# A change to a kernel

A Trainium2 kernel in Tile for eight cores. Each change is traced through the code before it is run; then its result is given, and at the end why.

## The inputs

From the reference program:

~~~python
kernel_name = 'mk_decoder_postln_d1_seqx_r8_0d24fe'
~~~

The reference program's inputs, by name, type and shape, before any split over the cores:

~~~text
x: bfloat16 [16, 100, 128]
ctx_1024: bfloat16 [16, 1444, 128]
L0_attn_Wh: bfloat16 [128, 128]
L0_attn_bh: bfloat16 [128]
L0_attn_Wq: bfloat16 [128, 128]
L0_attn_bq: bfloat16 [128]
L0_attn_Wk: bfloat16 [128, 128]
L0_attn_bk: bfloat16 [128]
L0_attn_Wv: bfloat16 [128, 128]
L0_attn_bv: bfloat16 [128]
L0_attn_beta: bfloat16 [128]
L0_attn_ln_w: bfloat16 [128]
L0_attn_ln_b: bfloat16 [128]
L0_attn_Wo: bfloat16 [128, 128]
L0_attn_bo: bfloat16 [128]
L0_xattn_qln_g: bfloat16 [128]
L0_xattn_qln_b: bfloat16 [128]
L0_xattn_kvln_g: bfloat16 [128]
L0_xattn_kvln_b: bfloat16 [128]
L0_xattn_Wq: bfloat16 [128, 128]
L0_xattn_Wk: bfloat16 [128, 128]
L0_xattn_Wv: bfloat16 [128, 128]
L0_xattn_Wg: bfloat16 [128, 128]
L0_xattn_bg: bfloat16 [128]
L0_xattn_Wo: bfloat16 [128, 128]
L0_ffn_Wr: bfloat16 [128, 8]
L0_ffn_Wg: bfloat16 [8, 128, 512]
L0_ffn_Wu: bfloat16 [8, 128, 512]
L0_ffn_Wd: bfloat16 [8, 512, 128]
~~~

## The kernel

This version passes the check below.

~~~python
import math
import numpy as np
import ml_dtypes
import concourse.tile as tile
from concourse import bass, mybir
N_CORES = 8
NB = 2
NQ = 100
C = 128
NH = 16
KEYS = 1444
NT = 11
REM = KEYS - NT * 128
NE = 8
HID = 512
EPS = 1e-5
HALF = 8 * NQ
DEPTH_SCALE = 1.0 / math.sqrt(12)
F32 = mybir.dt.float32
BF16 = mybir.dt.bfloat16
ALU = mybir.AluOpType
ACT = mybir.ActivationFunctionType
C_ID = 0
C_M144 = 128
C_HM = C_M144 + 144
C_END = C_HM + 4
def _consts():
    a = np.zeros((128, C_END), np.float32)
    a[:, C_ID:C_ID + 128] = np.eye(128)
    j = np.arange(128)
    a[:, C_M144:C_M144 + 128] = (j[:, None] % NH) == (j[None, :] % NH)
    a[:, C_M144 + 128:C_M144 + 144] = (j[:, None] % NH) == np.arange(NH)[None, :]
    for i in range(4):
        a[:, C_HM + i] = ((j % 32) // 8) == i
    return a.astype(ml_dtypes.bfloat16)
def input_shard_spec():
    ax = ("core_a", "core_b", "hbm")
    return {"x": (ax, None, None), "ctx_1024": (ax, None, None)}
def kernel(tc, ins, outs):
    nc = tc.nc
    x, ctx, out = ins["x"], ins["ctx_1024"], outs[0]
    V, S, G, T = nc.vector, nc.scalar, nc.gpsimd, nc.tensor
    consts_d = nc.inline_tensor(_consts())
    from contextlib import ExitStack
    with ExitStack() as es:
        cp = es.enter_context(tc.sbuf_pool(name="cp", bufs=1))
        wk = es.enter_context(tc.sbuf_pool(name="wk", bufs=2))
        pp = es.enter_context(tc.sbuf_pool(name="pp", bufs=4))
        ps = es.enter_context(tc.psum_pool(name="ps", bufs=2))
        def row(name):
            return ins[name][:].unsqueeze(0)
        def col(name):
            return ins[name][:].unsqueeze(1)
        xs = cp.tile([NQ, NB, C], BF16, name="xs")
        nc.sync.dma_start(out=xs[:], in_=x[:, :, :].rearrange("b n c -> n b c"))
        cst = cp.tile([128, C_END], BF16, name="cst")
        S.dma_start(out=cst[:], in_=consts_d[:])
        ident = cst[:, C_ID:C_ID + 128]
        m144 = cst[:, C_M144:C_M144 + 144]
        hmask = cst[:, C_HM:C_HM + 4]
        brow = cp.tile([1, 7, 128], BF16, name="brow")
        BK, BQ, BV, BH, BETA, BO, BG = range(7)
        for i, nm in ((BK, "attn_bk"), (BV, "attn_bv"), (BQ, "attn_bq"), (BH, "attn_bh"), (BETA, "attn_beta")):
            G.dma_start(out=brow[:, i, :], in_=row("L0_" + nm))
        wkvh = cp.tile([128, 3, 128], BF16, name="wkvh")
        wq = cp.tile([128, 128], BF16, name="wq")
        xw = cp.tile([128, 5, 128], BF16, name="xw")
        XQ, XK, XV, XG, XO = range(5)
        cx = cp.tile([128, 23, C], BF16, name="cx")
        wo = cp.tile([128, 128], BF16, name="wo")
        lnw_b = cp.tile([NQ, 128], BF16, name="lnw_b")
        lnb_b = cp.tile([NQ, 128], BF16, name="lnb_b")
        lncol = cp.tile([128, 4], BF16, name="lncol")
        def load_ctx(b, t0, n, eng):
            s0 = 12 * b + t0
            eng.dma_start(out=cx[:, s0:s0 + n, :],
                          in_=ctx[b, 128 * t0:128 * (t0 + n), :].rearrange("(p t) d -> p t d", t=n))
        V.memset(cx[:, 11, :], 0.0)
        nc.sync.dma_start(out=wkvh[:, 0, :], in_=ins["L0_attn_Wk"][:, :])
        nc.sync.dma_start(out=wq[:], in_=ins["L0_attn_Wq"][:, :])
        nc.sync.dma_start(out=wkvh[:, 1, :], in_=ins["L0_attn_Wv"][:, :])
        load_ctx(0, 0, 4, nc.sync)
        nc.sync.dma_start(out=wkvh[:, 2, :], in_=ins["L0_attn_Wh"][:, :])
        nc.sync.dma_start(out=xw[:, XK, :], in_=ins["L0_xattn_Wk"][:, :])
        nc.sync.dma_start(out=xw[:, XQ, :], in_=ins["L0_xattn_Wq"][:, :])
        nc.sync.dma_start(out=lnw_b[:], in_=ins["L0_attn_ln_w"][:].partition_broadcast(NQ))
        nc.sync.dma_start(out=lnb_b[:], in_=ins["L0_attn_ln_b"][:].partition_broadcast(NQ))
        nc.sync.dma_start(out=xw[:, XV, :], in_=ins["L0_xattn_Wv"][:, :])
        for i, nm in enumerate(["kvln_g", "kvln_b", "qln_g", "qln_b"]):
            G.dma_start(out=lncol[:, i:i + 1], in_=col("L0_xattn_" + nm))
        G.dma_start(out=brow[:, BO, :], in_=row("L0_attn_bo"))
        G.dma_start(out=brow[:, BG, :], in_=row("L0_xattn_bg"))
        nc.sync.dma_start(out=wo[:], in_=ins["L0_attn_Wo"][:, :])
        load_ctx(0, 4, 7, nc.sync)
        nc.sync.dma_start(out=xw[:, XG, :], in_=ins["L0_xattn_Wg"][:, :])
        nc.sync.dma_start(out=xw[:, XO, :], in_=ins["L0_xattn_Wo"][:, :])
        nc.sync.dma_start(out=cx[0:REM, 11, :], in_=ctx[0, 128 * NT:KEYS, :])
        nc.sync.dma_start(out=cx[64:64 + REM, 11, :], in_=ctx[1, 128 * NT:KEYS, :])
        load_ctx(1, 0, 11, nc.sync)
        wr = cp.tile([128, NE], BF16, name="wr")
        nc.sync.dma_start(out=wr[:], in_=ins["L0_ffn_Wr"][:, :])
        wg = cp.tile([128, NE, HID], BF16, name="wg")
        wu = cp.tile([128, NE, HID], BF16, name="wu")
        wd = cp.tile([128, NE, HID], BF16, name="wd")
        for h in range(2):
            e = slice(4 * h, 4 * h + 4)
            nc.sync.dma_start(out=wg[:, e, :], in_=ins["L0_ffn_Wg"][e].rearrange("e c h -> c e h"))
            nc.sync.dma_start(out=wu[:, e, :], in_=ins["L0_ffn_Wu"][e].rearrange("e c h -> c e h"))
            nc.sync.dma_start(out=wd[:, e, :].rearrange("p e (t c) -> p e t c", t=4),
                              in_=ins["L0_ffn_Wd"][e].rearrange("e (p t) c -> p e t c", t=4))
        ones = cp.tile([1, 2 * NQ], BF16, name="ones")
        V.memset(ones[:], 1.0)
        vo = cp.tile([NQ, NB, 144], BF16, name="vo")
        V.memset(vo[:, :, 128:144], 1.0)
        tw = cp.tile([1, 4], F32, name="tw")
        S.activation(tw[:, 0:1], ones[:, 0:1], ACT.Sigmoid)
        vext = cp.tile([128, 24, NH, 9], BF16, name="vext")
        V.memset(vext[:, 0:11, :, 8], 1.0)
        V.memset(vext[:, 12:23, :, 8], 1.0)
        for s_, k0 in ((11, 0), (23, 64)):
            G.memset(vext[:, s_, :, :], 0.0)
            G.memset(vext[k0:k0 + REM, s_, :, 8], 1.0)
        xhT = cp.tile([128, 23, 128], BF16, name="xhT")
        neghalf = cp.tile([128, 4], F32, name="neghalf")
        V.memset(neghalf[:], -0.5)
        epsc = cp.tile([128, 2], F32, name="epsc")
        V.memset(epsc[:, 0:1], EPS)
        V.memset(epsc[:, 1:2], EPS * EPS / (1.0 + EPS))
        Pb = [cp.tile([128, HALF + 28], BF16, name="P%d" % i) for i in range(4)]
        for i in range(4):
            G.memset(Pb[i][:, HALF:HALF + 28], 0.0)
        def psm(nm="mm", shape=(128, 512), dt=F32):
            return ps.tile(list(shape), dt, name=nm, tag="mm", bufs=2)
        def psp(nm="pp", shape=(128, 512), dt=F32):
            return ps.tile(list(shape), dt, name=nm, tag="pp", bufs=1)
        def pss():
            return ps.tile([128, 2, 512], F32, name="ss", tag="ss")
        def bn(src, nm):
            st = wk.tile([NQ, 6], F32, name="st" + nm)
            mv = wk.tile([NQ, 2], F32, name="mv" + nm)
            V.bn_stats(st[:], src)
            V.bn_aggr(mv[:], st[:])
            return mv
        def rsqrt(dst, var, eps):
            p, n = var.shape[0], var.shape[1]
            ve = wk.tile([128, 4], F32, name="ve")
            G.tensor_scalar_add(ve[0:p, 0:n], var, eps)
            G.tensor_tensor(out=dst, in0=ve[0:p, 0:n], in1=neghalf[0:p, 0:n], op=ALU.pow)
        xT = cp.tile([128, NB, NQ], BF16, name="xT")
        ks = cp.tile([NQ, NB, 128], BF16, name="ks")
        qT = cp.tile([128, NB, NQ], BF16, name="qT")
        hw = cp.tile([NQ, NB, 128], F32, name="hw")
        hb = cp.tile([NQ, NB, 128], F32, name="hb")
        hmf = cp.tile([128, 4], F32, name="hmf")
        wkm = cp.tile([128, 4, 128], BF16, name="wkm")
        A = cp.tile([128, 4, 512], BF16, name="A")
        wT = cp.tile([128, 3, 128], BF16, name="wT")
        lnf = cp.tile([128, 4], F32, name="lnf")
        Us = [[cp.tile([128, 400], BF16, name="U%d%d" % (b, g)) for g in range(4)] for b in range(NB)]
        x1s = [cp.tile([NQ, 128], F32, name="x1_%d" % b) for b in range(NB)]
        gates = [cp.tile([NQ, 128], F32, name="gate%d" % b) for b in range(NB)]
        x2s = [cp.tile([NQ, 128], F32, name="x2_%d" % b) for b in range(NB)]
        x2bs = [cp.tile([NQ, 128], BF16, name="x2b_%d" % b) for b in range(NB)]
        x2Ts = [cp.tile([128, NQ], BF16, name="x2T_%d" % b) for b in range(NB)]
        xcs = [cp.tile([128, NE, NQ], BF16, name="xc_%d" % b) for b in range(NB)]
        D = {}
        def phase_a(b):
            xb = xs[:, b, :]
            p2 = psm()
            T.matmul(p2[:, 0:144], lhsT=ks[:, b, :], rhs=vo[:, b, :], start=True, stop=True)
            M = wk.tile([128, 144], BF16, name="M")
            V.tensor_mul(M[:], p2[:, 0:144], m144)
            yield "kv"
            p3 = psm()
            T.matmul(p3[0:NQ, 0:144], lhsT=qT[:, b, :], rhs=M[:], start=True, stop=True)
            yield "num"
            r = wk.tile([NQ, 16], F32, name="rden")
            V.reciprocal(r[:], p3[0:NQ, 128:144])
            at = wk.tile([NQ, 128], F32, name="at")
            V.tensor_mul(at[:].rearrange("p (m h) -> p m h", h=NH),
                         p3[0:NQ, 0:128].rearrange("p (m h) -> p m h", h=NH),
                         r[:].unsqueeze(1).to_broadcast([NQ, 8, NH]))
            mv = bn(at[:], "a")
            rs = wk.tile([NQ, 1], F32, name="rsa")
            rsqrt(rs[:], mv[:, 1:2], EPS)
            yield "stat"
            V.scalar_tensor_tensor(at[:], in0=at[:], scalar=mv[:, 0:1], in1=hw[:, b, :],
                                   op0=ALU.subtract, op1=ALU.mult)
            yield "stt"
            if b:
                weights_c([1, 2])
                yield
            gt = wk.tile([NQ, 128], BF16, name="gt")
            V.scalar_tensor_tensor(gt[:], in0=at[:], scalar=rs[:], in1=hb[:, b, :], op0=ALU.mult, op1=ALU.add)
            yield "gt"
            if b:
                pb = phase_b(0)
                pull(pb)
                yield
                pull(pb, 5)
                yield
                yield
            p4 = psm()
            T.matmul(p4[0:NQ, 0:128], lhsT=ones[:, 0:NQ], rhs=brow[:, BO, :], start=True, stop=False)
            pg = psm("gTp", (128, NQ), BF16)
            T.transpose(pg[:], gt[:], ident[0:NQ, 0:NQ])
            yield "T"
            gT = wk.tile([128, NQ], BF16, name="gT")
            V.tensor_copy(gT[:], pg[:])
            yield "gT"
            if b:
                yield
            T.matmul(p4[0:NQ, 0:128], lhsT=gT[:], rhs=wo[:], start=False, stop=True)
            yield "wo"
            y = wk.tile([NQ, 128], F32, name="ya")
            V.scalar_tensor_tensor(y[:], in0=p4[0:NQ, 0:128], scalar=0.0, in1=xb, op0=ALU.max, op1=ALU.add)
            mv = bn(y[:], "b")
            r2 = wk.tile([NQ, 2], F32, name="r2")
            rsqrt(r2[:, 0:1], mv[:, 1:2], EPS * EPS / (1.0 + EPS))
            rsqrt(r2[:, 1:2], mv[:, 1:2], EPS)
            yield "stat2"
            if b:
                yield
                yield
            z = wk.tile([NQ, 128], BF16, name="z")
            V.tensor_scalar(z[:], y[:], mv[:, 0:1], r2[:, 0:1], op0=ALU.subtract, op1=ALU.mult)
            yield "z"
            if b:
                yield
            pz = psm("zTp", (128, NQ), BF16)
            T.transpose(pz[:], z[:], ident[0:NQ, 0:NQ])
            yield "zT"
            qn = wk.tile([128, NQ], BF16, name="qn")
            V.tensor_scalar(qn[:], pz[:], lnf[:, 2:3], lnf[:, 3:4], op0=ALU.mult, op1=ALU.add)
            D["a", b] = (y, mv, r2, qn)
            yield "qn"
        def make_u(b):
            qn = D["a", b][3]
            ups = []
            for g in range(4):
                up = psm()[:] if g < 2 or b else u2[:, g % 2, :]
                for i in range(4):
                    T.matmul(up[:, NQ * i:NQ * i + NQ], lhsT=A[:, g, 128 * i:128 * i + 128], rhs=qn[:],
                             start=True, stop=True)
                if b == 0 and g % 2 == 0:
                    u2 = pss()
                    S.copy(out=Us[b][g][:], in_=up[:, 0:400])
                else:
                    V.tensor_copy(Us[b][g][:], up[:, 0:400])
                yield
        def phase_b(b):
            y, mv, r2, qn = D["a", b]
            V.tensor_scalar(x1s[b][:], y[:], mv[:, 0:1], r2[:, 1:2], op0=ALU.subtract, op1=ALU.mult)
            p6 = psm()
            T.matmul(p6[0:NQ, 0:128], lhsT=ones[:, 0:NQ], rhs=brow[:, BG, :], start=True, stop=False)
            T.matmul(p6[0:NQ, 0:128], lhsT=qn[:], rhs=wT[:, 1, :], start=False, stop=True)
            yield
            yield
            S.activation(gates[b][:], p6[0:NQ, 0:128], ACT.Tanh, scale=0.5)
            G.tensor_scalar(gates[b][:], gates[b][:], 1.0, 0.5, op0=ALU.add, op1=ALU.mult)
            yield
        groups = {0: (0, 2), 6: (2, 2), 1: (4, 4), 2: (8, 4), 3: (12, 4), 4: (16, 4), 5: (20, 3)}
        def pbn(gi, t):
            t0, n = groups[gi]
            if t == 0:
                D["p", gi] = (wk.tile([128, 4, 6], F32, name="cst6"), wk.tile([128, 4, 2], F32, name="cmv", bufs=3),
                              wk.tile([128, 4], F32, name="crs", bufs=3))
            if t < n:
                V.bn_stats(D["p", gi][0][:, t, :], cx[:, t0 + t, :])
        def paggr(gi):
            t0, n = groups[gi]
            st, mv, rs = D["p", gi]
            for t in range(n):
                V.bn_aggr(mv[:, t, :], st[:, t, :])
            rsqrt(rs[:, 0:n], mv[:, 0:n, 1], EPS)
        def pnorm(gi, half):
            t0, n = groups[gi]
            st, mv, rs = D["p", gi]
            if half == 0:
                D["xh", gi] = wk.tile([128, 4, 128], BF16, name="xh")
            xh = D["xh", gi]
            for t in range(2 * half, min(n, 2 * half + 2)):
                eng = V if gi in (0, 6) else G
                eng.tensor_scalar(xh[:, t, :], cx[:, t0 + t, :], mv[:, t, 0:1], rs[:, t:t + 1],
                                  op0=ALU.subtract, op1=ALU.mult)
        def ptrans(gi):
            t0, n = groups[gi]
            pt = psp("xhTp", (128, 4, 128), BF16)
            for t in range(n):
                T.transpose(pt[:, t, :], D["xh", gi][:, t, :], ident)
                if t == n - 1:
                    V.tensor_scalar(xhT[:, t0:t0 + n, :], pt[:, 0:n, :], lnf[:, 0:1], lnf[:, 1:2],
                                    op0=ALU.mult, op1=ALU.add)
                    if gi == 2:
                        V.memset(xhT[:, 11, REM:64], 0.0)
                        V.memset(xhT[:, 11, 64 + REM:128], 0.0)
                yield
        def vproj(gi):
            t0, n = groups[gi]
            pv = psp()
            for t in range(n):
                T.matmul(pv[:, 128 * t:128 * t + 128], lhsT=xhT[:, t0 + t, :], rhs=wT[:, 0, :], start=True, stop=True)
                if t < n - 1:
                    yield
            m = 3 if gi == 2 else n
            V.tensor_copy(vext[:, t0:t0 + m, :, 0:8],
                          pv[:, 0:128 * m].rearrange("p (t h e) -> p t h e", h=NH, e=8))
            if gi == 2:
                for s_, k0 in ((11, 0), (23, 64)):
                    V.tensor_copy(vext[k0:k0 + REM, s_, :, 0:8],
                                  pv[k0:k0 + REM, 384:512].rearrange("p (h e) -> p h e", e=8))
            yield
        SC = 1.0 / math.sqrt(8.0)
        def score(k, slot, half, parts):
            P = Pb[k % 4]
            sp = pss()
            for g2 in range(2):
                for (b, k0, kn) in parts:
                    T.matmul(sp[k0:k0 + kn, g2, 0:400], lhsT=xhT[:, slot, k0:k0 + kn],
                             rhs=Us[b][2 * half + g2][:], start=True, stop=True, tile_position=(0, k0))
            S.activation(P[:, 0:HALF].rearrange("p (g c) -> p g c", g=2), sp[:, :, 0:400], ACT.Exp, scale=SC)
        def apply(k, slot, half, parts):
            P = Pb[k % 4]
            for (b, k0, kn) in parts:
                vs = 23 if k0 else slot
                for h in range(8):
                    hh = 8 * half + h
                    T.matmul(acc[:, b, 9 * hh:9 * hh + 9], lhsT=P[:, NQ * h:NQ * h + 128],
                             rhs=vext[:, vs, hh, :], start=(k == 0 and h == 0),
                             stop=(slot == (11 if b == 0 else 22)), skip_group_check=True)
        def layernorm(y, dsts):
            mv = bn(y, "c")
            rs = wk.tile([NQ, 1], F32, name="rsc")
            rsqrt(rs[:], mv[:, 1:2], EPS)
            yield 2
            for d in dsts:
                V.tensor_scalar(d, y, mv[:, 0:1], rs[:], op0=ALU.subtract, op1=ALU.mult)
        def post_attn(b):
            t9 = acc[0:NQ, b, :].rearrange("q (h e) -> q h e", e=9)
            r = wk.tile([NQ, NH], F32, name="rx")
            V.reciprocal(r[:], t9[:, :, 8])
            yg = wk.tile([NQ, NH, 8], F32, name="yg")
            V.tensor_mul(yg[:], t9[:, :, 0:8], r[:].unsqueeze(2).to_broadcast([NQ, NH, 8]))
            yb = wk.tile([NQ, 128], BF16, name="yb")
            V.tensor_mul(yb[:], yg[:].rearrange("q h e -> q (h e)"), gates[b][:])
            yield 1
            py = psm("yTp", (128, NQ), BF16)
            T.transpose(py[:], yb[:], ident[0:NQ, 0:NQ])
            yield 0
            yT = wk.tile([128, NQ], BF16, name="yT")
            V.tensor_copy(yT[:], py[:])
            yield 1
            po = psm()
            T.matmul(po[0:NQ, 0:128], lhsT=yT[:], rhs=wT[:, 2, :], start=True, stop=True)
            yield 0
            y = wk.tile([NQ, 128], F32, name="yx")
            V.tensor_add(y[:], po[0:NQ, 0:128], x1s[b][:])
            yield from layernorm(y[:], [x2bs[b][:], x2s[b][:]])
            yield 1
        def route(b):
            px = psm("x2Tp", (128, NQ), BF16)
            T.transpose(px[:], x2bs[b][:], ident[0:NQ, 0:NQ])
            yield 0
            V.tensor_copy(x2Ts[b][:], px[:])
            yield 1
            pr = psm()
            T.matmul(pr[0:NQ, 0:NE], lhsT=x2Ts[b][:], rhs=wr[:], start=True, stop=True)
            yield 0
            mx = wk.tile([NQ, 8], F32, name="mx")
            V.max(mx[:], pr[0:NQ, 0:NE])
            nm = wk.tile([NQ, 1], F32, name="nmx")
            V.tensor_scalar(nm[:], mx[:, 0:1], mx[:, 1:2], -0.5, op0=ALU.add, op1=ALU.mult)
            mk = wk.tile([NQ, NE], F32, name="mk")
            V.tensor_scalar(mk[:], pr[0:NQ, 0:NE], mx[:, 1:2], 0.5 * DEPTH_SCALE, op0=ALU.is_ge, op1=ALU.mult)
            yield 1
            th = wk.tile([NQ, NE], F32, name="th")
            S.activation(th[:], pr[0:NQ, 0:NE], ACT.Tanh, bias=nm[:])
            yield 1
            cw = wk.tile([NQ, NE], BF16, name="cw")
            V.scalar_tensor_tensor(cw[:], in0=th[:], scalar=1.0, in1=mk[:], op0=ALU.add, op1=ALU.mult)
            dg = wk.tile([NQ, NE, NQ], BF16, name="dg")
            for k in range(2):
                V.tensor_mul(dg[:, 4 * k:4 * k + 4, :], ident[0:NQ, 0:NQ].unsqueeze(1).to_broadcast([NQ, 4, NQ]),
                             cw[:, 4 * k:4 * k + 4].unsqueeze(2).to_broadcast([NQ, 4, NQ]))
                yield 1
                pc = psm()
                T.matmul(pc[:, 0:400], lhsT=x2bs[b][:], rhs=dg[:, 4 * k:4 * k + 4, :].rearrange("q e n -> q (e n)"),
                         start=True, stop=True)
                yield 0
                dst = xcs[b][:, 4 * k:4 * k + 4, :].rearrange("c e n -> c (e n)")
                if b == 1:
                    S.copy(out=dst, in_=pc[:, 0:400])
                else:
                    V.tensor_copy(dst, pc[:, 0:400])
                yield 1
        def lagged(g):
            for lag in g:
                for _ in range((lag or 0) + 1):
                    yield
        mine = [cp.tile([NQ, C], BF16, name="mine%d" % b) for b in range(NB)]
        def ffn(b):
            xT2, xc = x2Ts[b], xcs[b]
            po = psm("facc")
            hs = {}
            def gu(e):
                pgu = pss()
                for t in range(4):
                    T.matmul(pgu[:, 0, NQ * t:NQ * t + NQ], lhsT=wg[:, e, t::4], rhs=xT2[:], start=True, stop=True)
                for t in range(4):
                    T.matmul(pgu[:, 1, NQ * t:NQ * t + NQ], lhsT=wu[:, e, t::4], rhs=xc[:, e, :], start=True, stop=True)
                sg = wk.tile([128, 400], BF16, name="sg")
                S.activation(sg[:], pgu[:, 0, 0:400], ACT.Silu)
                hh = wk.tile([128, 400], BF16, name="hh")
                V.tensor_mul(hh[:], sg[:], pgu[:, 1, 0:400])
                hs[e] = hh
            def down(e):
                for t in range(4):
                    T.matmul(po[0:NQ, 0:128], lhsT=hs[e][:, NQ * t:NQ * t + NQ], rhs=wd[:, e, 128 * t:128 * t + 128],
                             start=(e == 0 and t == 0), stop=(e == NE - 1 and t == 3))
            for e in range(NE):
                gu(e)
                yield
                if e:
                    down(e - 1)
            yield
            down(NE - 1)
            y = wk.tile([NQ, 128], F32, name="yf")
            V.tensor_add(y[:], po[0:NQ, 0:128], x2s[b][:])
            yield from layernorm(y[:], [mine[b][:]])
            yield
        def weights_a():
            for i in range(4):
                S.mul(wkm[:, i, :], xw[:, XK, :], hmf[:, i:i + 1])
        def weights_b():
            for gp in range(2):
                pa = pss()
                for g2 in range(2):
                    g = 2 * gp + g2
                    T.matmul(pa[:, g2, :], lhsT=xw[32 * g:32 * g + 32, XQ, :],
                             rhs=wkm[32 * g:32 * g + 32, :, :].rearrange("p i d -> p (i d)"),
                             start=True, stop=True, tile_position=(32 * g, 0))
                S.copy(out=A[:, 2 * gp:2 * gp + 2, :], in_=pa[:])
        def weights_c(ks_):
            pt = psm("wTp", (128, 3, 128), BF16)
            for k in ks_:
                T.transpose(pt[:, k, :], xw[:, (XV, XG, XO)[k], :], ident)
            S.copy(out=wT[:, ks_[0]:ks_[-1] + 1, :], in_=pt[:, ks_[0]:ks_[-1] + 1, :])
        def pull(g, n=1):
            for _ in range(n):
                if next(g, "end") == "end":
                    return
        def chain(*gs):
            for g in gs:
                yield from g
        man = es.enter_context(tc.manual_schedule())
        V.tensor_copy(hmf[:], hmask)
        ptx = psm("xTp", (128, NB, NQ), BF16)
        for b in range(NB):
            T.transpose(ptx[:, b, :], xs[:, b, :], ident[0:NQ, 0:NQ])
        V.tensor_copy(xT[:], ptx[:])
        pkv = [pss() for b in range(NB)]
        def proj(b, i, wi, rows):
            o = pkv[b][0:NQ, 0 if i < 2 else 1, 128 * (i % 2):128 * (i % 2) + 128]
            T.matmul(o, lhsT=xT[:, b, :], rhs=wkvh[:, wi, :], start=True, stop=False)
            for j, rr in enumerate(rows):
                T.matmul(o, lhsT=ones[:, 0:NQ], rhs=brow[:, rr, :], start=False, stop=(j == len(rows) - 1))
            return o
        ko = proj(0, 0, 0, [BK])
        S.activation(ks[:, 0, :], ko, ACT.Sigmoid)
        vp = psm("vp")
        T.matmul(vp[0:NQ, 0:128], lhsT=xT[:, 0, :], rhs=wkvh[:, 1, :], start=True, stop=False)
        T.matmul(vp[0:NQ, 0:128], lhsT=ones[:, 0:NQ], rhs=brow[:, BV, :], start=False, stop=True)
        V.tensor_copy(vo[:, 0, 0:128], vp[0:NQ, 0:128])
        pq = psm("pq")
        T.matmul(pq[:, 0:200], lhsT=wq[:], rhs=xT[:].rearrange("c b q -> c (b q)"), start=True, stop=False)
        T.matmul(pq[:, 0:200], lhsT=brow[:, BQ, :], rhs=ones[:], start=False, stop=True)
        S.activation(qT[:].rearrange("c b q -> c (b q)"), pq[:, 0:200], ACT.Sigmoid)
        a0 = phase_a(0)
        pull(a0)
        k1 = proj(1, 0, 0, [BK])
        S.activation(ks[:, 1, :], k1, ACT.Sigmoid)
        S.activation(tw[:, 1:2], epsc[0:1, 0:1], ACT.Exp)
        weights_a()
        pbn(0, 0)
        pbn(0, 1)
        pull(a0)
        h0 = proj(0, 3, 2, [BH, BETA])
        pull(a0)
        V.tensor_mul(hw[:, 0, :], h0, lnw_b[:])
        G.tensor_copy(lnf[:], lncol[:])
        G.tensor_scalar_mul(lnf[:, 2:3], lnf[:, 2:3], (1.0 + EPS) ** -0.5)
        pull(a0)
        V.tensor_mul(hb[:, 0, :], h0, lnb_b[:])
        paggr(0)
        pull(a0)
        pull(a0)
        pbn(6, 0)
        pull(a0)
        pull(a0)
        pbn(6, 1)
        weights_b()
        vh = psp("vh")
        for (c0, wi, rows) in ((0, 1, [BV]), (128, 2, [BH, BETA])):
            o = vh[0:NQ, c0:c0 + 128]
            T.matmul(o, lhsT=xT[:, 1, :], rhs=wkvh[:, wi, :], start=True, stop=False)
            for rr in rows:
                T.matmul(o, lhsT=ones[:, 0:NQ], rhs=brow[:, rr, :], start=False, stop=(rr == rows[-1]))
        weights_c([0])
        pull(a0)
        S.copy(out=vo[:, 1, 0:128], in_=vh[0:NQ, 0:128])
        V.tensor_mul(hw[:, 1, :], vh[0:NQ, 128:256], lnw_b[:])
        V.tensor_mul(hb[:, 1, :], vh[0:NQ, 128:256], lnb_b[:])
        pnorm(0, 0)
        pull(a0)
        paggr(6)
        for _ in ptrans(0):
            pass
        pull(a0)
        pull(a0)
        pbn(1, 0)
        pbn(1, 1)
        a1 = phase_a(1)
        pull(a1)
        mu0 = make_u(0)
        pull(mu0)
        pull(mu0)
        pbn(1, 2)
        pull(mu0, 9)
        pbn(1, 3)
        paggr(1)
        pnorm(6, 0)
        pull(a1)
        acc = ps.tile([128, 2, 144], F32, name="acc", tag="acc", bufs=1)
        steps = []
        for t in range(NT):
            for half in range(2):
                steps.append((t, half, [(0, 0, 128)]))
        for half in range(2):
            steps.append((11, half, [(0, 0, 64), (1, 64, 64)]))
        for t in range(NT):
            for half in range(2):
                steps.append((12 + t, half, [(1, 0, 128)]))
        fill = {}
        def at(k, g, n=100):
            for i in range(k, k + n):
                fill.setdefault(i, []).append(g)
        def call(f, *args):
            f(*args)
            yield
        def twice(g):
            while next(g, "end") != "end":
                next(g, "end")
                yield
        at(0, twice(ptrans(6)), 1)
        at(1, twice(vproj(0)), 1)
        at(2, twice(vproj(6)), 1)
        at(1, chain(a1, make_u(1)))
        at(30, phase_b(1))
        for g in range(1, 6):
            j = 8 * g
            if g > 1:
                for t in range(4):
                    at(j - 16 + t, call(pbn, g, t), 1)
                at(j - 12, call(paggr, g), 1)
            at(j - 10 if g > 1 else 0, call(pnorm, g, 0), 1)
            at(j - 9 if g > 1 else 0, call(pnorm, g, 1), 1)
            at(j - 8 if g > 1 else 3, twice(ptrans(g)), 2)
            at(j - 4 if g > 1 else 6, twice(vproj(g)), 2)
        at(26, lagged(chain(post_attn(0), route(0))))
        for k, st in enumerate(steps):
            score(k, *st)
            if k >= 2:
                apply(k - 2, *steps[k - 2])
            for g in fill.get(k, []):
                pull(g)
        for k in (44, 45):
            apply(k, *steps[k])
        for k in range(46, 90):
            for g in fill.get(k, []):
                pull(g)
        S.activation(tw[:, 3:4], epsc[0:1, 0:1], ACT.Silu)
        f0 = ffn(0)
        c1 = chain(post_attn(1), route(1))
        pull(c1)
        for _ in range(14):
            pull(f0)
            pull(c1)
        pull(c1, 100)
        pull(f0, 100)
        f1 = ffn(1)
        pull(f1, 100)
        every = [cp.tile([NQ, N_CORES, C], BF16, name="every%d" % b) for b in range(NB)]
        for b in range(NB):
            with tc.collective(replica_groups=[list(range(8))], shared_outs=[every[b][:]], sems=1) as cc:
                (recv,) = cc.sems
                cc.remote_dma_broadcast_einops(every[b][:], mine[b][:], remote_sem=recv, repeat="R p f -> S p R f")
                cc.wait_inc(recv, 16, acquire=[every[b][:]])
            nc.sync.dma_start(out=out[b::2, :, :].rearrange("r n c -> n r c"), in_=every[b][:])
~~~

## The check

Each version is built for the chip and then run in the instruction-level simulator with its race detector on. The run must end, and the outputs must be finite and agree with the reference within bounds. A version can fail by a data race, a semaphore race, a deadlock, NaN or inf, wrong values, a read of memory that it has not written, or a refusal by the build. The simulator fills memory that was never written with NaN and refuses most reads of bytes that still belong to an earlier tile. Tile gives a tile its slot at its first write; tiles of one tag take their slots in the order in which the code first writes them, while other ready work may be reordered; a deadlock over slots is found when the kernel is built. The race detector takes semaphore waits and drains, with what follows from them, as order. Queue order serves between TensorE's matmuls and transposes, except in the row-tile case below; on another engine it does not order a compute instruction's write after an earlier compute instruction's read, whatever the distance. It also counts as data races, when nothing orders them, two engines on one PSUM bank and 32-partition quadrant, reads included; two matmuls from different row tiles of one tiling mode into one bank and quadrant; and two Pool instructions in which different Q7 cores both read or both write the same 16 partitions, the cores being counted from each operand's start partition. A wait on an engine's compute instruction covers its earlier compute instructions. Most reads of SBUF or PSUM bytes last written under another tensor's name are refused, padding included.

## Change 1, to the kernel above

~~~diff
--- before.py
+++ after.py
@@ -280,7 +280,7 @@
                 D["xh", gi] = wk.tile([128, 4, 128], BF16, name="xh")
             xh = D["xh", gi]
             for t in range(2 * half, min(n, 2 * half + 2)):
-                eng = V if gi in (0, 6) else G
+                eng = G if half == 0 and gi not in (0, 6) else V
                 eng.tensor_scalar(xh[:, t, :], cx[:, t0 + t, :], mv[:, t, 0:1], rs[:, t:t + 1],
                                   op0=ALU.subtract, op1=ALU.mult)
         def ptrans(gi):
@@ -487,8 +487,6 @@
         h0 = proj(0, 3, 2, [BH, BETA])
         pull(a0)
         V.tensor_mul(hw[:, 0, :], h0, lnw_b[:])
-        G.tensor_copy(lnf[:], lncol[:])
-        G.tensor_scalar_mul(lnf[:, 2:3], lnf[:, 2:3], (1.0 + EPS) ** -0.5)
         pull(a0)
         V.tensor_mul(hb[:, 0, :], h0, lnb_b[:])
         paggr(0)
@@ -499,6 +497,8 @@
         pull(a0)
         pbn(6, 1)
         weights_b()
+        S.copy(out=lnf[:], in_=lncol[:])
+        S.mul(lnf[:, 2:3], lnf[:, 2:3], (1.0 + EPS) ** -0.5)
         vh = psp("vh")
         for (c0, wi, rows) in ((0, 1, [BV]), (128, 2, [BH, BETA])):
             o = vh[0:NQ, c0:c0 + 128]
@@ -554,18 +554,18 @@
         at(0, twice(ptrans(6)), 1)
         at(1, twice(vproj(0)), 1)
         at(2, twice(vproj(6)), 1)
-        at(1, chain(a1, make_u(1)))
+        at(2, chain(a1, make_u(1)))
         at(30, phase_b(1))
         for g in range(1, 6):
             j = 8 * g
             if g > 1:
                 for t in range(4):
-                    at(j - 16 + t, call(pbn, g, t), 1)
-                at(j - 12, call(paggr, g), 1)
-            at(j - 10 if g > 1 else 0, call(pnorm, g, 0), 1)
-            at(j - 9 if g > 1 else 0, call(pnorm, g, 1), 1)
-            at(j - 8 if g > 1 else 3, twice(ptrans(g)), 2)
-            at(j - 4 if g > 1 else 6, twice(vproj(g)), 2)
+                    at(max(j - 18, 0) + t, call(pbn, g, t), 1)
+                at(max(j - 14, 4), call(paggr, g), 1)
+            at(j - 12 if g > 1 else 0, call(pnorm, g, 0), 1)
+            at(j - 11 if g > 1 else 1, call(pnorm, g, 1), 1)
+            at(j - 8 if g > 1 else 4, twice(ptrans(g)), 2)
+            at(j - 4 if g > 1 else 7, twice(vproj(g)), 2)
         at(26, lagged(chain(post_attn(0), route(0))))
         for k, st in enumerate(steps):
             score(k, *st)
~~~

### Trace

1. The hunks, in order.
 - `pnorm`: the engine becomes G only for half 0 of groups 1 to 5, otherwise V. Touches `xh` (tag xh, 2 slots), `cx`, `cmv`, `crs`.
 - Prologue: the two G writes of `lnf` are removed.
 - After `weights_b()`: `S.copy` and `S.mul` write `lnf` instead.
 - `at(1, chain(a1, make_u(1)))` becomes `at(2, ...)`. Touches the mm tag, every tile of phase_a(1), and `Us[1][0..3]`.
 - Group loop: `pbn` and `paggr` move two steps earlier (clamped at 0 and 4), and `pnorm` two earlier for g > 1. For group 1, `pnorm` half 1 moves from 0 to 1, `ptrans` from 3 to 4 and `vproj` from 6 to 7.

2. `pnorm` engine. The operands are `xh[:, t, :]` (bf16 SBUF), `cx` (bf16 SBUF), and fp32 `[128, 1]` pointer scalars from `mv` and `rs`, all starting at partition 0. No PSUM operand is involved, so both G and V may run it. The VectorE page allows two pointer scalars of one dtype, and both are fp32. Each instruction has only one SBUF tensor input, so the two-input hang cannot arise. The halves write different t of one tile, and `T.transpose` reads them later through Tile's dependencies. Closed.

3. Does anything read `lnf` before its new write? Readers are `ptrans` (columns 0 and 1) and the `qn` line of phase_a (columns 2 and 3). The a0 yields are kv 1, num 2, stat 3, stt 4, gt 5, T 6, gT 7, wo 8, stat2 9, z 10, zT 11, qn 12. Eight pulls come before `weights_b()`, so a0 stands at wo there. The ninth pull follows `weights_c([0])`, and `ptrans(0)` comes after the tenth. The first reader of `lnf` is therefore `for _ in ptrans(0)`, after `S.mul`. ScalarE copies bf16 to fp32 and multiplies by a constant, both in SBUF, and Tile places the waits for the in-place column. Closed by that loop's position.

4. Group order. The loop body is `score(k)`, `apply(k-2)`, then the fills of k in registration order. For g=2, `pbn` runs at k=0..3, `paggr` at 4, `pnorm` half 0 at 4 (registered after `paggr`) and half 1 at 5, `ptrans` at 8 and 9, and `vproj` at 12 and 13. For g=3, `pbn` runs at 6..9, `paggr` at 10, `pnorm` at 12 and 13, and `ptrans` at 16 and 17. For g=5, `pbn` runs at 22..25 (t=3 is skipped since n=3), `paggr` at 26, `pnorm` at 28 and 29, and `ptrans` at 32 and 33. Statistics precede their readers each time.

5. Do rotating slots cross?
 - `cst6` has 2 slots: group 2's first write at k=0 takes group 6's, and `paggr(6)` was issued in the prologue.
 - `cmv` and `crs` have 3 slots: group 2 takes group 0's at k=4, and `pnorm(0, 0)` is past.
 - `xh` has 2 slots: group 1 at k=0 takes group 0's, already transposed by `ptrans(0)`. Group 2 at k=4 takes group 6's, transposed at k=0. Group 3 at k=12 takes group 1's, transposed by k=5.
 All of these close by count.

6. The pp tag has one slot. Its order is `ptrans(6)` at 0, `vproj(0)` at 1, `vproj(6)` at 2, `ptrans(1)` at 4 and 5, `vproj(1)` at 7 and 8, `ptrans(2)` at 8 and 9. At k=8 both touch pp. `vproj(1)` was registered first, and its second pull issues t=2, t=3 and the copy out, so the slot is finished before `pt` is written. Group 1's `xhT` is complete at k=5 for `score(8)`, and its `vext` at k=8 for `apply(8)`, issued at k=10. Closed.

7. The chain shift. `Us[1]` is read when a step has a part with b=1. Steps 0 to 21 have b=0 only; steps 22 and 23 are `(11, half, [(0, 0, 64), (1, 64, 64)])`. `score(22)` reads `Us[1][0]` and `Us[1][1]`; `score(23)` reads `Us[1][2]` and `Us[1][3]` through `rhs=Us[b][2 * half + g2][:]`. Is each written by then?

8. The a1 yields with b=1:
 - kv 1, num 2, stat 3, stt 4;
 - after `weights_c([1, 2])` 5, gt 6;
 - three around `phase_b(0)`: 7, 8, 9;
 - T 10, gT 11, extra 12, wo 13, stat2 14, two extras 15 and 16;
 - z 17, extra 18, zT 19, qn 20.
 Then `make_u(1)` yields once per g: 21, 22, 23, 24.

9. The prologue pulls a1 twice: after `a1 = phase_a(1)` (yield 1) and after `pnorm(6, 0)` (yield 2). The fill now starts at k=2 with one pull per step, so yield n is reached at k = n - 1. At k=2 this gives stat 3; at k=10, gT 11; at k=19, qn 20. The g=0 body, `V.tensor_copy(Us[b][g][:], up[:, 0:400])`, is issued in the pull at k=20, g=1 at 21, g=2 at 22, g=3 at 23.

10. `score(22)` is issued before the fills of 22 and finds `Us[1][0]` and `Us[1][1]` written. `score(23)` finds `Us[1][2]` written at k=22. `Us[1][3]` is written only in the fill of k=23, after `score(23)`. Under the old `at(1, ...)`, yield n fell at k = n - 2, so g=3 was issued at 22, just in time.

11. Could something else have filled U13? It is its own `cp` tile named `"U%d%d" % (b, g)`, and the only writers of `Us` are the two copies in `make_u`. Could the later copy be ordered before the matmul? A dependency follows program order, so the later copy becomes a write after that read. The matmul `sp[64:128, 1, 0:400]` thus takes `Us[1][3]` with no write before it.

12. The rest of the chain: `phase_b(1)` at k=30 finds `D["a", 1]` set at k=19, and `gates[0]`, made by `phase_b(0)` within a1, precedes `post_attn(0)` at 26. Both hold.

13. Weighing: one fault, certain on every schedule. `score(23)` reads U13 one fill too early. Bytes never written would be refused or read as NaN; since the tile has no first write by then, the earliest sign is a read of unwritten memory. The forecast is a failure by a read of never-written memory.

Verdict before the run: it reads memory that it has not written, or goes out of bounds (chance of passing: 3 in 100).

### Result

The version read memory that it had not written, or went out of bounds.

~~~text
concourse.bass_interp.WorkerFailure: Worker process crashed during simulation: 1 (exit code 1), 2 (exit code 1), 3 (exit code 1), 4 (exit code 1), 5 (exit code 1), 6 (exit code 1), 7 (exit code 1), 8 (exit code 1)
Worker 1 raised RuntimeError: Attempt to read data for sbuf tensor U13_204 (id: 49) accessed memory that's uninitialized
(The other workers' errors are in this exception's `raised`, and on stderr.)
~~~

## Trying a fix

Steps 9 and 10 found it: U13_204 in the message is Us[1][3], read by score(23) before the fill of k=23 writes it. The line at(2, chain(a1, make_u(1))) set this off. A repair must issue the chain's 24th yield by k=22; starting at 1 does so.

~~~diff
--- before.py
+++ after.py
@@ -555,5 +555,5 @@
         at(1, twice(vproj(0)), 1)
         at(2, twice(vproj(6)), 1)
-        at(2, chain(a1, make_u(1)))
+        at(1, chain(a1, make_u(1)))
         at(30, phase_b(1))
         for g in range(1, 6):
~~~

With the start at 1, yield n falls at k = n - 2, so the copy into Us[1][3] is issued at k=22, before score(23). The new risk is the chain meeting the moved statistics and normalisations of the groups; they share only the short-lived ve tag, and the pp, xh, cst6, cmv and crs counts stay closed. The Vector and Scalar moves remain. A second fault hidden by the first seems unlikely. Chance of passing: 93 in 100.

The patched version passed the check.

The run confirms that starting the chain at 1 closes the read; the patched version was not run on a chip. This is a cure: the copy again precedes its reader in the code. It gives up the chain's one-step delay and keeps the rest of the change. "must issue the chain's 24th yield by k=22" is too narrow: dropping one yield that `if b:` adds in `phase_a` would also serve. No run here tested the other hunks one by one.

## Why change 1 failed

The rule is the check's refusal of unwritten reads: a dependency joins a read to writes issued earlier in the code, so no wait could hold the matmul for a copy issued after it. Before the change, `at(1, ...)` protected the read by count alone, with no step to spare: the copy was issued in the fill of k=22 and read by `score(23)`. A chip (not run) would be harmed too: by the code's order the matmul would multiply whatever those bytes held.

The trace in hindsight. The forecast was right. Steps 8 to 10 decided it, and they hold: 24 yields, two spent in the prologue, "`Us[1][3]` is written only in the fill of k=23, after `score(23)`". The result settles step 11's question whether anything else fills the tile, and step 13's choice of earliest sign. The failing run did not test the values of the later schedule in steps 4 to 6, because it stopped on this read; the patched version keeps those lines and passed.

To carry over. When a fill generator is moved in a hand-issued schedule, count its yields, including prologue pulls, to the step that issues its last write, and compare that with the first step that reads it, noting whether fills run before or after the reader within a step.
